# Contract phase: the reload schedule of the hidden activations over the five resident buffers, and the sync and scalar instruction streams that drive it

A Trainium2 kernel in raw Bass, reviewed for correctness before it was run.

## The reference

~~~python
import numpy as np
import jax
import jax.numpy as jnp
def _softmax(x, axis=-1):
    return jax.nn.softmax(x, axis=axis)
def _gelu(x):
    return jax.nn.gelu(x, approximate=True)
def _silu(x):
    return jax.nn.silu(x)
def _sigmoid(x):
    return jax.nn.sigmoid(x)
def _layernorm(x, axis=-1, eps=1e-05):
    m = jnp.mean(x, axis=axis, keepdims=True)
    v = jnp.var(x, axis=axis, keepdims=True)
    return (x - m) / jnp.sqrt(v + eps)
def _scatter_add(tgt, idx, src, axis=0):
    return tgt.at[idx].add(src)
def _segment_sum(src, seg, n):
    return jax.ops.segment_sum(src, seg, n)
kernel_name = 'mk_xattn_ffn_d1_seqx_r2_e6674e'
def setup_inputs(seed: int=0):
    np.random.seed(seed)
    _w = jnp.asarray
    def _rec_inputs():
        import jax
        import jax.numpy as jnp
        _rk = jax.random.key(seed)
        x = 7.22e-05 + 1 * jax.random.normal(jax.random.fold_in(_rk, 1), (4, 2048, 512), jnp.float32)
        _lenS = 2048 - jax.random.randint(jax.random.fold_in(_rk, 7), (4,), 0, max(1, 2048 // 4) + 1, jnp.int32)
        _lenS2 = 77 - jax.random.randint(jax.random.fold_in(_rk, 8), (4,), 0, max(1, 77 // 4) + 1, jnp.int32)
        _ctx_1024P = jax.random.normal(jax.random.fold_in(_rk, 11), (4, 16, 512), jnp.float32)
        _ctx_1024c = jax.random.dirichlet(jax.random.fold_in(_rk, 511), 0.3 * jnp.ones((16,), jnp.float32), (4, 77))
        _ctx_1024t = jnp.einsum('bsk,bkd->bsd', _ctx_1024c, _ctx_1024P)
        _ctx_1024t = _ctx_1024t * jax.lax.rsqrt(jnp.mean(jnp.square(_ctx_1024t)) + 1e-12) * 0.953939
        ctx_1024 = 4.13588e-05 + 0.999923 * (_ctx_1024t + 0.3 * jax.random.normal(jax.random.fold_in(_rk, 611), (4, 77, 512), jnp.float32))
        return (x, ctx_1024)
    x, ctx_1024 = _rec_inputs()
    def _L0_xattn_setup():
        import jax, jax.numpy as jnp
        import numpy as np
        N_HEADS = 16
        def _split(x, n_heads):
            b, s, d = x.shape
            return x.reshape(b, s, n_heads, d // n_heads).transpose(0, 2, 1, 3)
        key = jax.random.key(seed)
        k1, k2, k3, k4, k5 = jax.random.split(key, 5)
        B, S, D = (4, 1024, 512)
        q = jax.random.normal(k1, (B, S, D), dtype=jnp.float32)
        k = jax.random.normal(k2, (B, S, D), dtype=jnp.float32)
        v = jax.random.normal(k3, (B, S, D), dtype=jnp.float32)
        Wq = jax.random.normal(k4, (D, D), dtype=jnp.float32) * D ** (-0.5)
        Wo = jax.random.normal(k5, (D, D), dtype=jnp.float32) * D ** (-0.5)
        return {'q': q, 'k': k, 'v': v, 'Wq': Wq, 'Wo': Wo}
    _L0_xattn_all = _L0_xattn_setup()
    _L0_xattn_in = {k: v for k, v in _L0_xattn_all.items() if k in ('Wq', 'Wo')}
    del _L0_xattn_all
    def _L0_ffn_setup():
        import jax, jax.numpy as jnp
        import numpy as np
        QMAX = 127.0
        def _ste_round(v):
            return v + jax.lax.stop_gradient(jnp.round(v) - v)
        def _act_fake_quant(x, clip_factor):
            scale = jax.nn.sigmoid(clip_factor) * jnp.max(jnp.abs(x)) / QMAX
            return jnp.clip(_ste_round(x / scale), -QMAX - 1.0, QMAX) * scale
        def _weight_fake_quant(w):
            scale = jnp.max(jnp.abs(w), axis=1, keepdims=True) / QMAX
            return jnp.clip(_ste_round(w / scale), -QMAX - 1.0, QMAX) * scale
        key = jax.random.key(seed)
        k1, k2, k3, k4 = jax.random.split(key, 4)
        B, S, H, I = (8, 4096, 512, 1408)
        return {'x': jax.random.normal(k1, (B, S, H), dtype=jnp.float32), 'clip_x': jnp.full((1,), 4.0, dtype=jnp.float32), 'clip_down': jnp.full((1,), 4.0, dtype=jnp.float32), 'w_gate': jax.random.normal(k2, (I, H), dtype=jnp.float32) * 0.02, 'w_up': jax.random.normal(k3, (I, H), dtype=jnp.float32) * 0.02, 'w_down': jax.random.normal(k4, (H, I), dtype=jnp.float32) * 0.02}
    _L0_ffn_all = _L0_ffn_setup()
    _L0_ffn_in = {k: v for k, v in _L0_ffn_all.items() if k in ('clip_x', 'clip_down', 'w_gate', 'w_up', 'w_down')}
    del _L0_ffn_all
    return {'x': x, 'ctx_1024': ctx_1024, 'L0_xattn_Wq': _L0_xattn_in['Wq'], 'L0_xattn_Wo': _L0_xattn_in['Wo'], 'L0_ffn_clip_x': _L0_ffn_in['clip_x'], 'L0_ffn_clip_down': _L0_ffn_in['clip_down'], 'L0_ffn_w_gate': _L0_ffn_in['w_gate'], 'L0_ffn_w_up': _L0_ffn_in['w_up'], 'L0_ffn_w_down': _L0_ffn_in['w_down']}
def reference(x, ctx_1024, L0_xattn_Wq, L0_xattn_Wo, L0_ffn_clip_x, L0_ffn_clip_down, L0_ffn_w_gate, L0_ffn_w_up, L0_ffn_w_down):
    import jax
    import jax.numpy as jnp
    def _L0_xattn_ref(q, k, v, Wq, Wo):
        import jax, jax.numpy as jnp
        import numpy as np
        N_HEADS = 16
        def _split(x, n_heads):
            b, s, d = x.shape
            return x.reshape(b, s, n_heads, d // n_heads).transpose(0, 2, 1, 3)
        d_model = q.shape[-1]
        d_k = d_model // N_HEADS
        Q = _split(q @ Wq.T, N_HEADS)
        K = _split(k @ Wq.T, N_HEADS)
        V = _split(v @ Wq.T, N_HEADS)
        scores = jnp.einsum('bhqd,bhkd->bhqk', Q, K) / jnp.sqrt(jnp.asarray(d_k, Q.dtype))
        attn = jax.nn.softmax(scores, axis=-1)
        out = jnp.einsum('bhqk,bhkd->bhqd', attn, V)
        b, h, s, dk = out.shape
        out = out.transpose(0, 2, 1, 3).reshape(b, s, h * dk)
        return out @ Wo.T
    def _L0_ffn_ref(x, clip_x, clip_down, w_gate, w_up, w_down):
        import jax, jax.numpy as jnp
        import numpy as np
        QMAX = 127.0
        def _ste_round(v):
            return v + jax.lax.stop_gradient(jnp.round(v) - v)
        def _act_fake_quant(x, clip_factor):
            scale = jax.nn.sigmoid(clip_factor) * jnp.max(jnp.abs(x)) / QMAX
            return jnp.clip(_ste_round(x / scale), -QMAX - 1.0, QMAX) * scale
        def _weight_fake_quant(w):
            scale = jnp.max(jnp.abs(w), axis=1, keepdims=True) / QMAX
            return jnp.clip(_ste_round(w / scale), -QMAX - 1.0, QMAX) * scale
        xq = _act_fake_quant(x, clip_x[0])
        gate = jnp.einsum('bsh,ih->bsi', xq, _weight_fake_quant(w_gate))
        up = jnp.einsum('bsh,ih->bsi', xq, _weight_fake_quant(w_up))
        h = _act_fake_quant(jax.nn.silu(gate) * up, clip_down[0])
        return jnp.einsum('bsi,hi->bsh', h, _weight_fake_quant(w_down))
    x = x + _L0_xattn_ref(_layernorm(x, axis=-1), ctx_1024, ctx_1024, L0_xattn_Wq, L0_xattn_Wo)
    x = x + _L0_ffn_ref(_layernorm(x, axis=-1), L0_ffn_clip_x, L0_ffn_clip_down, L0_ffn_w_gate, L0_ffn_w_up, L0_ffn_w_down)
    return x
_drawn_inputs = setup_inputs
def setup_inputs(seed=0):
    import zlib
    import numpy as np
    out = dict(_drawn_inputs(seed))
    spreads = {}
    factors = {}
    for name, (base, spread) in spreads.items():
        noise = np.random.default_rng([zlib.crc32(name.encode()), seed]).standard_normal(out[name].shape)
        drawn = base * np.exp(spread * noise) if base else spread * noise
        out[name] = jnp.asarray(drawn.astype(out[name].dtype))
    for name, factor in factors.items():
        out[name] = (out[name] * factor).astype(out[name].dtype)
    return out
~~~

## The kernel before

This version passed the check below.

Parts that the change does not touch are left out, as marked.

~~~python
from contextlib import ExitStack
import numpy as np
import concourse.bass as bass
from concourse import mybir
P = 128
F32 = mybir.dt.float32
F32R = mybir.dt.float32r
BF16 = mybir.dt.bfloat16
I8 = mybir.dt.int8
ACT = mybir.ActivationFunctionType
ALU = mybir.AluOpType
AX = mybir.AxisListType
RMAX = bass.bass_isa.ReduceOp.max
BATCH, SEQ, D = 4, 2048, 512
KEYS = 77
HEADS = 16
DH = D // HEADS
INNER = 1408
EPS = 1e-5
QMAX = 127.0
KT = D // P
HG = P // DH
GROUPS = D // P
TOK = 512
TT = TOK // P
BLOCKS = BATCH * SEQ // TOK
BPB = SEQ // TOK
TILES = BLOCKS * TT
IT = INNER // P
SM_SCALE = float(DH) ** -0.5
HELD_FROM = 12
STEPS = 4 * BLOCKS
assert GROUPS == 4 and TT == 4 and BPB % 2 == 0 and BLOCKS % 2 == 0
def held(b, p):
    if b is None or b < HELD_FROM:
        return p
    return 2 + b - HELD_FROM if b < BLOCKS - 1 else 0
def after(eng, sem, n, cap=STEPS):
    if isinstance(n, int):
        if n <= 0:
            return
        n = min(n, cap)
    eng.wait_ge(sem, n)
class Chain:
    def __init__(self, eng, sem):
        self.eng, self.sem, self.n, self.base = eng, sem, 0, 0
    def step(self, ins):
        ins.then_inc(self.sem, 1)
        self.n += 1
        self.eng.wait_ge(self.sem, self.base + self.n)
    def enter_loop(self, u, per_turn):
        self.before, self.per = self.base + self.n, per_turn
# ... lines 53 to 56 left out
def xattn_ffn(nc, x, ctxT, WqT, WoT, clip_x, clip_down, w_gate, w_up, w_down, ident, headmask, negsel, out):
    dram = lambda n, s, dt: nc.dram_tensor(n, s, dt, kind="Internal").ap()
# ... lines 59 to 67 left out
    with ExitStack() as top:
        keep = lambda n, s, dt=F32: top.enter_context(nc.sbuf_tensor(n, s, dt))
# ... lines 70 to 79 left out
        with ExitStack() as ffn:
            keep2 = lambda n, s, dt=F32: ffn.enter_context(nc.sbuf_tensor(n, s, dt))
# ... lines 82 to 86 left out
def prepare(nc, ctxT, WqT, clip_x, clip_down, w_gate, w_up, w_down, ident, headmask,
            kbd_d, kst_d, v_d, gu_d, dn_d, id32, id16, wscale, dscale, clips, sig):
    NK = BATCH * KEYS
    with ExitStack() as st:
        sb = lambda n, s, dt=F32: st.enter_context(nc.sbuf_tensor(n, s, dt))
        ps = lambda n, s, dt=F32: st.enter_context(nc.psum_tensor(n, s, dt))
        sem = lambda n: st.enter_context(nc.semaphore(n))
# ... lines 94 to 120 left out
        NT = IT + (IT + 1) // 2
        with nc.Block() as block:
# ... lines 123 to 153 left out
            def _(act):
                act.wait_ge(in_c, 32)
                nc.scalar.activation(esig[:], clips[:], ACT.Exp, scale=-1.0).then_inc(s_esig, 1)
                for b in range(BATCH):
                    act.wait_ge(s_k, GROUPS + b + 1)
                    nc.scalar.activation(v[:, b].rearrange("k (g h r) -> k g h r", g=GROUPS, h=HG),
                                         kp[0:KEYS, (GROUPS + b) % 2].rearrange("k (g r h) -> k g h r", g=GROUPS, h=HG), ACT.Copy).then_inc(s_kev, 1)
                act.wait_ge(s_inv, 1)
                for t in range(2 * IT):
                    if t == IT:
                        act.wait_ge(s_inv, 2)
                    nc.scalar.activation(code[:, t], raw[:, t], ACT.Copy, scale=inv[:, t:t + 1]).then_inc(s_code, 1)
                act.wait_ge(s_inv, 3)
                for t in range(KT):
                    nc.scalar.activation(coded[:, t], rawd[:, t], ACT.Copy,
                                         scale=inv[:, 2 * IT + t:2 * IT + t + 1]).then_inc(s_code, 1)
            @block.vector
            def _(dve):
# ... lines 172 to 181 left out
                for n, (lo, hi, src, s_in) in enumerate(((0, IT, raw[:, 0:IT], in_g), (IT, 2 * IT, raw[:, IT:], in_u),
                                                         (2 * IT, 2 * IT + KT, rawd[:], in_d))):
                    dve.wait_ge(s_in, 16)
                    own.step(nc.vector.tensor_reduce(amax[:, lo:hi], src, AX.X, ALU.max, apply_absolute_value=True))
                    sc = dsc[:] if n == 2 else wscale[:, lo:hi]
                    own.step(nc.vector.tensor_scalar(sc, amax[:, lo:hi], 1.0 / QMAX, None, ALU.mult))
                    nc.vector.reciprocal(inv[:, lo:hi], sc).then_inc(s_inv, 1)
                for t in range(KT):
                    nc.vector.tensor_scalar(diag[:, t], id32[:], dsc[:, t:t + 1], None, ALU.mult).then_inc(s_diag, 1)
# ... lines 191 to 193 left out
                for n in range(NT):
                    dve.wait_ge(s_t, n + 1)
                    if n < IT:
                        nc.vector.tensor_copy(gut[:, :, 2 * P * n:2 * P * (n + 1)],
                                              tp[:, n % 3].rearrange("p (k c) -> p k c", k=KT)).then_inc(s_tev, 1)
                    else:
                        a = 2 * (n - IT)
                        w = min(2, IT - a)
                        nc.vector.tensor_copy(dnt[:, a:a + w], tp[:, n % 3, 0:w * D].rearrange("p (k c) -> p k c", c=D)).then_inc(s_tev, 1)
                    if n == 5:
                        dve.wait_ge(s_code, 2 * IT + KT)
                        nc.vector.tensor_copy(codedb[:], coded[:]).then_inc(s_codedb, 1)
                dve.wait_ge(s_ds, 1)
                own.step(nc.vector.tensor_copy(dscale[:], sp_[:]))
            @block.tensor
            def _(pe):
# ... lines 210 to 217 left out
                for b in range(BATCH):
                    pe.wait_ge(s_kev, 2 * GROUPS if b >= 1 else 2 * (GROUPS - 1))
                    if b >= 2:
                        pe.wait_ge(s_kev, 2 * GROUPS + b - 1)
# ... lines 222 to 257 left out
def attend(nc, x_t, WqT, WoT, negsel, kbd_d, kst_d, v_d, x1_d, id32, id16, mom):
    STK = 3 * DH + HEADS
    with ExitStack() as st:
        sb = lambda n, s, dt=F32: st.enter_context(nc.sbuf_tensor(n, s, dt))
        ps = lambda n, s, dt=F32: st.enter_context(nc.psum_tensor(n, s, dt))
        sem = lambda n: st.enter_context(nc.semaphore(n))
# ... lines 264 to 294 left out
        S = ps("a_S", [P, 4, 512])
        Q = ps("a_Q", [P, 512])
        O = ps("a_O", [P, 512])
        A = ps("a_A", [P, 512])
        DN = ps("a_DN", [P, 512])
        xa_in = [[sem(f"a_xa_in{p}{g}") for g in range(TT)] for p in range(2)]
        xr_in = [sem(f"a_xr_in{g}") for g in range(TT)]
        x1_out = [sem(f"a_x1_out{g}") for g in range(TT)]
        qst_in = [sem(f"a_qst_in{g}") for g in range(GROUPS)]
        kv_in = [sem(f"a_kv_in{p}") for p in range(2)]
        (kbd_in, w_in, c_in, m_in, w_split, consts, ve_rdy, r0_rdy, rs_rdy, normed, transposed, xnT_h, xnT_l,
         q_done, qT_h, qT_l, scored, m_scored, maxed, m_turned, mT_rdy, exped, valued, ln_done,
         rcp_rdy, att_rdy, aT_h, aT_l, projected, x1_rdy, mom_rdy, own_d, own_a) = (sem("a_" + n) for n in (
             "kbd_in", "w_in", "c_in", "m_in", "w_split", "consts", "ve_rdy", "r0_rdy", "rs_rdy", "normed",
             "transposed", "xnT_h", "xnT_l", "q_done", "qT_h", "qT_l", "scored", "m_scored", "maxed",
             "m_turned", "mT_rdy", "exped", "valued", "ln_done", "rcp_rdy", "att_rdy", "aT_h", "aT_l",
             "projected", "x1_rdy", "mom_rdy", "own_d", "own_a"))
        FIRST, LOOP_FROM = -12, 8
        TURNS = (BLOCKS - 6) // 2
        def run(engine, setup, slot, chain=None, per_turn=0, final=None):
            def one(u, k, looped):
                def item(lag):
                    return Item(u, k + lag) if looped or 0 <= k + lag < STEPS else None
                slot(u, k, item, looped)
            setup()
            for k in range(FIRST, LOOP_FROM):
                one(0, k, False)
            with engine.Fori(0, TURNS) as u:
                if chain:
                    chain.enter_loop(u, per_turn)
# ... lines 325 to 330 left out
            if final:
                final()
        with nc.Block() as block:
            @block.sync
            def _(sp):
# ... lines 336 to 345 left out
                def slot(u, k, item, looped):
                    if (n := item(-4)):
                        if not looped and n.n < 4:
                            sp.wait_ge(w_split, 4)
                        after(sp, x1_out[n.g], 16 * n.block, 1 << 30)
                        sp.dma_start(xr[:, n.g], x_t[n.block, n.g]).then_inc(xr_in[n.g], 16)
                    if k % 4 == 1 and (n := item(3)):
                        after(sp, valued, n.n - 4)
                        sp.dma_start(kst[0:3 * DH, n.par].bitcast(F32), kst_d[n.batch]).then_inc(kv_in[n.par], 16)
                        sp.dma_start(v[:, n.par], v_d[n.batch]).then_inc(kv_in[n.par], 16)
                    if (n := item(3)):
                        if not looped and n.n < 4:
                            sp.wait_ge(qT_l, n.n + 1)
                        else:
                            sp.wait_ge(scored, n.n - 3)
                        for row, part in enumerate((0, 1, 0)):
                            sp.dma_start(qst[DH * row:DH * (row + 1), n.g].bitcast(F32), qT[:, n.g % 2, part].bitcast(F32)
                                         ).then_inc(qst_in[n.g], 16)
                    if k % 4 == 0 and (n := item(0)):
                        sp.wait_ge(mT_rdy, n.block + 1)
                        sp.dma_start(qst[3 * DH:STK].rearrange("r g h n -> r (g h) n").bitcast(F32),
                                     mT[:].bitcast(F32).unsqueeze(1).to_broadcast([HEADS, HEADS, TOK])).then_inc(m_in, 16)
                    if (n := item(-7)):
                        sp.wait_ge(mom_rdy, n.n + 1)
                        sp.dma_start(x1_d[n.block, n.g], xr[:, n.g]).then_inc(x1_out[n.g], 16)
                    if (n := item(16)) and (looped or n.n >= 8):
                        after(sp, transposed, n.n - 7)
                        sp.dma_start(xa[:, n.par, n.g], x_t[n.block, n.g]).then_inc(xa_in[n.par][n.g], 16)
                    if k % 4 == 3 and (n := item(5)) and (looped or n.n > 0):
                        after(sp, m_scored, n.n)
                        sp.dma_start(kbd[:].bitcast(F32), kbd_d[n.batch]).then_inc(kbd_in, 16)
                def final():
                    for g in range(TT):
                        sp.wait_ge(x1_out[g], 16 * BLOCKS)
                run(sp, setup, slot, final=final)
            @block.gpsimd
# ... lines 382 to 388 left out
            def _(act):
                def setup():
                    nc.scalar.preload_act_table_set("natural_log_exp_and_others")
                    for n, w in enumerate((wq, wo)):
                        act.wait_ge(w_in, 16 * (n + 1))
                        nc.scalar.activation(w[:, 0], xr[:], ACT.Copy).then_inc(w_split, 1)
                def slot(u, k, item, looped):
                    done = item(-2)
                    if done:
# ... lines 398 to 400 left out
                        after(act, att_rdy, done.n)
                        nc.scalar.activation(rcp[:], lnd[:], ACT.Exp, scale=-1.0).then_inc(rcp_rdy, 1)
                    if (n := item(8)):
                        if n.g == 0:
                            act.wait_ge(rs_rdy, n.block + 1)
                        t = xa[:, n.par, n.g]
                        nc.scalar.activation(t, t, ACT.Identity, bias=nb[:, n.g:n.g + 1], scale=rs[:, n.g:n.g + 1]).then_inc(normed, 1)
                    if done:
                        act.wait_ge(att_rdy, done.n + 1)
                        nc.scalar.activation(aT[:, done.par, 0, done.g], att[:], ACT.Copy).then_inc(aT_h, 1)
                    if (n := item(4)):
                        after(act, qst_in[(n.g - 2) % 4], 16 * 3 * (n.block + (0 if n.g < 2 else 1)), 1 << 30)
                        act.wait_ge(q_done, n.n + 1)
                        nc.scalar.activation(qT[:, n.g % 2, 0], Q[:], ACT.Copy).then_inc(qT_h, 1)
                    if (n := item(-1)):
                        act.wait_ge(scored, n.n + 1)
                        nc.scalar.activation(pr[:], S[0:KEYS], ACT.Exp, scale=SM_SCALE).then_inc(exped, 1)
                    if k % 4 == 3 and (n := item(12)):
                        act.wait_ge(ve_rdy, n.block + 1)
                        nc.scalar.activation(lnv[:], ve[:], ACT.Ln).then_inc(own_a, 1)
                        act.wait_ge(own_a, n.block + 1)
                        nc.scalar.activation(r0[:], lnv[:], ACT.Exp, scale=-0.5).then_inc(r0_rdy, 1)
                    if (n := item(8)):
                        act.wait_ge(transposed, n.n + 1)
                        nc.scalar.activation(xnT[:, n.par, 0, :, P * n.g:P * (n.g + 1)],
                                             Q[:].rearrange("p (k t) -> p k t", k=KT), ACT.Copy).then_inc(xnT_h, 1)
                run(act, setup, slot)
            @block.vector
            def _(dve):
# ... lines 430 to 434 left out
                def slot(u, k, item, looped):
# ... lines 436 to 449 left out
                    if done:
                        dve.wait_ge(aT_h, done.n + 1)
                        nc.vector.tensor_tensor(aT[:, done.par, 1, done.g], att[:], aT[:, done.par, 0, done.g].bitcast(F32),
                                                ALU.subtract).then_inc(aT_l, 1)
                    if k % 4 == 0 and (n := item(0)):
                        after(dve, m_in, 16 * n.block, 1 << 30)
                        dve.wait_ge(m_turned, n.block + 1)
# ... lines 457 to 465 left out
                    if (n := item(-7)):
# ... lines 467 to 471 left out
                        nc.vector.tensor_copy(mom[:, n.block, n.g], mv1[:, n.g]).then_inc(mom_rdy, 1)
                    if new and new.g == 3:
                        after(dve, normed, new.n - 3)
                        dve.wait_ge(r0_rdy, new.block + 1)
# ... lines 476 to 495 left out
            def _(pe):
                def setup():
                    pe.wait_ge(consts, 3)
                def slot(u, k, item, looped):
                    if (n := item(4)):
                        if not looped:
                            pe.wait_ge(w_split, 2)
                        after(pe, xnT_h, n.n + 4)
# ... lines 504 to 513 left out
                    if now:
# ... lines 515 to 523 left out
                        mm.then_inc(scored, 1)
                    if k % 4 == 0 and (n := item(0)):
                        after(pe, maxed, n.n + 4)
                        after(pe, x1_rdy, n.n - 6)
# ... lines 528 to 530 left out
                    if (n := item(-6)):
                        if not looped:
                            pe.wait_ge(w_split, 4)
                        after(pe, aT_l, n.n - n.g + 4)
                        after(pe, x1_rdy, n.n)
                        if k % 4 == 0 and item(0):
                            pe.wait_ge(mT_rdy, item(0).block + 1)
                        ins = 0
# ... lines 539 to 572 left out
def expand(nc, x1_d, h_d, gu_d, dn_d, dn, h, hmax, mom, sig, wscale, id16):
    GU = 3
    with ExitStack() as st:
        sb = lambda n, s, dt=F32: st.enter_context(nc.sbuf_tensor(n, s, dt))
        ps = lambda n, s, dt=F32: st.enter_context(nc.psum_tensor(n, s, dt))
        sem = lambda n: st.enter_context(nc.semaphore(n))
        ve, lnv, r0, rt, rs, lo, hi = (sb("x_" + n, [P, TILES]) for n in ("ve", "lnv", "r0", "rt", "rs", "lo", "hi"))
        xmul = sb("x_mul", [P, TILES])
        xadd = sb("x_add", [P, TILES])
        gus = sb("x_gus", [P, 2 * IT])
        tmax, gmax, sx, inv = (sb("x_" + n, [P, 1]) for n in ("tmax", "gmax", "sx", "inv"))
        gu = sb("e_gu", [P, KT, 2 * INNER], BF16)
        x1 = sb("e_x1", [P, 2, TT, D])
        c8 = sb("e_c8", [P, 2, TT, D], I8)
        cb = sb("e_cb", [P, 2, TT, D], BF16)
        cT = sb("e_cT", [P, 2, KT, TOK], BF16)
        sg = sb("e_sg", [P, 2, TOK])
        hm = sb("e_hm", [P, 2, IT])
        G = ps("e_G", [P, GU, TOK])
        U = ps("e_U", [P, GU, TOK])
        T = ps("e_T", [P, 2, 2 * TOK], BF16)
        s_ve, s_r0, s_tmax, s_gmax, s_own, s_aown, s_scale, dn_in = (sem("x_" + n) for n in (
            "ve", "r0", "tmax", "gmax", "own", "aown", "scale", "dn_in"))
        x1_in = [sem(f"e_x1_in{p}") for p in range(2)]
        h_out = [sem(f"e_h_out{p}") for p in range(2)]
        coded, cast, turned, cT_rdy, gated, upped, silued, h_rdy, h_maxed, s_acc = (sem("e_" + n) for n in (
            "coded", "cast", "turned", "cT_rdy", "gated", "upped", "silued", "h_rdy", "h_maxed", "acc"))
        CHUNKS = ((0, 4), (4, 8), (8, IT))
        gu_in = [sem(f"e_gu_in{n}") for n in range(len(CHUNKS))]
        m4 = mom[:].rearrange("p b t m -> p (b t) m")
        mean, var, top, low = (m4[:, :, k] for k in range(4))
        gud = gu_d.rearrange("p (k s n) -> p k s n", k=KT, s=2)
        gus4 = gu[:].rearrange("p k (s n) -> p k s n", s=2)
        def bank_before(t):
            return GU if t >= GU else (IT - max(s for s in range(IT) if s % GU == t % GU)) + t
        def run(engine, blk):
            blk(0, 0)
            blk(0, 1)
            with engine.Fori(1, HELD_FROM // 2) as u:
                for p in range(2):
                    blk(u, p)
            for b in range(HELD_FROM, BLOCKS):
                blk(b // 2, b % 2)
        def number(u, p):
            return 2 * u + p if isinstance(u, int) else None
        def more(u, p):
            return number(u, p) != BLOCKS - 1
        def place(u, p):
            return held(number(u, p), p)
        with nc.Block() as block:
            @block.sync
            def _(sp):
                sp.dma_start(x1[:, 0], x1_d[0].rearrange("t p d -> p t d")).then_inc(x1_in[0], 16)
                for n, (a, z) in enumerate(CHUNKS):
                    for s in range(2):
                        sp.dma_start(gus4[:, :, s, P * a:P * z], gud[:, :, s, P * a:P * z]).then_inc(gu_in[n], 16)
                    if n == 0:
                        sp.dma_start(x1[:, 1], x1_d[1].rearrange("t p d -> p t d")).then_inc(x1_in[1], 16)
                sp.dma_start(dn[:].rearrange("p k n -> p (k n)"), dn_d).then_inc(dn_in, 16)
                def blk(u, p):
                    b = 2 * u + p
                    if number(u, p) is None or number(u, p) < BLOCKS - 2:
                        sp.wait_ge(coded, (b + 1) * TT)
                        sp.dma_start(x1[:, p], x1_d[b + 2].rearrange("t p d -> p t d")).then_inc(x1_in[p], 16)
                    if number(u, p) is None or number(u, p) < HELD_FROM:
                        for a, z in CHUNKS:
                            sp.wait_ge(h_rdy, b * IT + z)
                            sp.dma_start(h_d[b, :, TOK * a:TOK * z], h[:, p, a:z].rearrange("p t n -> p (t n)")).then_inc(h_out[p], 16)
                run(sp, blk)
                sp.wait_ge(dn_in, 16)
                for p in range(2):
                    sp.wait_ge(h_out[p], 16 * len(CHUNKS) * HELD_FROM // 2)
            @block.gpsimd
            def _(pool):
# ... lines 647 to 649 left out
            def _(act):
                def code(u, p, t):
                    b = 2 * u + p
                    if t == 0:
                        act.wait_ge(x1_in[p], 16 * (u + 1))
                        after(act, turned, b - 1, BLOCKS)
                    nc.scalar.activation(c8[:, p, t], x1[:, p, t], ACT.Identity, bias=xadd[:, bass.ds(b * TT + t, 1)],
                                         scale=xmul[:, bass.ds(b * TT + t, 1)]).then_inc(coded, 1)
                    if t == TT - 1:
                        act.wait_ge(coded, (b + 1) * TT)
                        nc.scalar.activation(cb[:, p], c8[:, p], ACT.Copy).then_inc(cast, 1)
                def blk(u, p):
                    b = 2 * u + p
                    for t in range(IT):
                        act.wait_ge(gated, b * IT + t + 1)
                        s = (p * IT + t) % 2
                        after(act, h_rdy, b * IT + t - 1, 1 << 30)
                        nc.scalar.activation(sg[:, s], G[:, t % GU], ACT.Silu, scale=gus[:, t:t + 1]).then_inc(silued, 1)
                        if more(u, p) and 1 <= t <= TT:
                            code(u + p, 1 - p, t - 1)
                act.wait_ge(s_ve, 1)
                nc.scalar.activation(lnv[:], ve[:], ACT.Ln).then_inc(s_aown, 1)
                act.wait_ge(s_aown, 1)
                nc.scalar.activation(r0[:], lnv[:], ACT.Exp, scale=-0.5).then_inc(s_r0, 1)
                act.wait_ge(s_scale, 1)
                for t in range(TT):
                    code(0, 0, t)
                run(act, blk)
            @block.vector
            def _(dve):
                own = Chain(dve, s_own)
                nc.vector.tensor_scalar(ve[:], var, EPS, None, ALU.add).then_inc(s_ve, 1)
                own.step(nc.vector.tensor_tensor(hi[:], top, mean, ALU.subtract))
                own.step(nc.vector.tensor_tensor(lo[:], mean, low, ALU.subtract))
                own.step(nc.vector.tensor_tensor(hi[:], hi[:], lo[:], ALU.max))
                dve.wait_ge(s_r0, 1)
                own.step(nc.vector.tensor_tensor(rt[:], r0[:], r0[:], ALU.mult))
                own.step(nc.vector.tensor_tensor(rt[:], rt[:], ve[:], ALU.mult))
                own.step(nc.vector.tensor_scalar(rt[:], rt[:], -0.5, 1.5, ALU.mult, ALU.add))
                own.step(nc.vector.tensor_tensor(rs[:], rt[:], r0[:], ALU.mult))
                own.step(nc.vector.tensor_tensor(hi[:], hi[:], rs[:], ALU.mult))
                nc.vector.tensor_reduce(tmax[:], hi[:], AX.X, ALU.max).then_inc(s_tmax, 1)
                dve.wait_ge(s_gmax, 1)
                own.step(nc.vector.tensor_scalar(sx[:], gmax[:], sig[:, 0:1], 1.0 / QMAX, ALU.mult, ALU.mult))
# ... lines 694 to 699 left out
                def take(u, p):
# ... lines 701 to 704 left out
                    ins.then_inc(cT_rdy, 1)
                def blk(u, p):
                    b = 2 * u + p
                    for t in range(IT):
                        dve.wait_ge(silued, b * IT + t + 1)
                        dve.wait_ge(upped, b * IT + t + 1)
                        if t == 0 and number(u, p) not in range(HELD_FROM, BLOCKS - 1):
                            stored = HELD_FROM // 2 if number(u, p) == BLOCKS - 1 else u
                            after(dve, h_out[place(u, p)], 16 * len(CHUNKS) * stored, 1 << 30)
                        s = (p * IT + t) % 2
                        nc.vector.scalar_tensor_tensor(out=h[:, place(u, p), t], in0=U[:, t % GU], scalar=gus[:, IT + t:IT + t + 1],
                                                       in1=sg[:, s], op0=ALU.mult, op1=ALU.mult).then_inc(h_rdy, 1)
                        if t > 0:
                            dve.wait_ge(h_rdy, b * IT + t)
                            nc.vector.tensor_reduce(hm[:, p, t - 1:t], h[:, place(u, p), t - 1], AX.X, ALU.max, apply_absolute_value=True)
                        if more(u, p) and t == 8:
                            take(u + p, 1 - p)
                    dve.wait_ge(h_rdy, b * IT + IT)
                    nc.vector.tensor_reduce(hm[:, p, IT - 1:IT], h[:, place(u, p), IT - 1], AX.X, ALU.max,
                                            apply_absolute_value=True).then_inc(h_maxed, 1)
                    dve.wait_ge(h_maxed, b + 1)
                    dve.wait_ge(s_acc, b + 1)
                    nc.vector.tensor_tensor(hmax[:], hmax[:], hm[:, p], ALU.max).then_inc(s_acc, 1)
                take(0, 0)
                run(dve, blk)
            @block.tensor
            def _(pe):
                def turn(u, p):
                    b = 2 * u + p
                    pe.wait_ge(cast, b + 1)
                    after(pe, cT_rdy, b, BLOCKS)
                    for k in range(KT):
                        for t in range(TT):
                            mm = nc.tensor.transpose(T[:, k // 2, TOK * (k % 2) + P * t:TOK * (k % 2) + P * (t + 1)],
                                                     cb[:, p, t, P * k:P * (k + 1)], id16[:])
                    mm.then_inc(turned, 1)
                def blk(u, p):
                    b = 2 * u + p
                    pe.wait_ge(cT_rdy, b + 1)
                    for t in range(IT):
                        if number(u, p) == 0:
                            for n, (a, z) in enumerate(CHUNKS):
                                if t == a:
                                    pe.wait_ge(gu_in[n], 32)
                        n = b * IT + t - bank_before(t) + 1
                        after(pe, silued, n, 1 << 30)
                        for k in range(KT):
                            mm = nc.tensor.matmul(G[:, t % GU], gu[:, k, P * t:P * (t + 1)], cT[:, p, k], start=(k == 0), stop=(k == KT - 1))
                        mm.then_inc(gated, 1)
                        after(pe, h_rdy, n, 1 << 30)
                        for k in range(KT):
                            mm = nc.tensor.matmul(U[:, t % GU], gu[:, k, INNER + P * t:INNER + P * (t + 1)], cT[:, p, k],
                                                  start=(k == 0), stop=(k == KT - 1))
                        mm.then_inc(upped, 1)
                        if more(u, p) and t == 7:
                            turn(u + p, 1 - p)
                turn(0, 0)
                run(pe, blk)
def contract(nc, h_d, x1_d, out_t, dn, h, hmax, sig, dscale):
    HELD = [(HELD_FROM - 1, (HELD_FROM - 1) % 2), (BLOCKS - 1, held(BLOCKS - 1, 1))] + [
        (b, held(b, b % 2)) for b in range(HELD_FROM, BLOCKS - 1)]
    NH = len(HELD)
    assert NH % 2 == 1 and [buf for _, buf in HELD[:2]] == [1, 0]
    with ExitStack() as st:
        sb = lambda n, s, dt=F32: st.enter_context(nc.sbuf_tensor(n, s, dt))
        ps = lambda n, s, dt=F32: st.enter_context(nc.psum_tensor(n, s, dt))
        sem = lambda n: st.enter_context(nc.semaphore(n))
        tmax, gmax, sh = (sb("h_" + n, [P, 1]) for n in ("tmax", "gmax", "sh"))
        hinv = sb("h_inv", [P, 1])
        dns = sb("h_dns", [P, D])
        c8 = sb("c_c8", [P, 2, IT, TOK], I8)
        cb = sb("c_cb", [P, 2, IT, TOK], BF16)
        x1 = sb("c_x1", [P, 2, TT, D])
        y = sb("c_y", [P, 2, TT, D])
        Y = ps("c_Y", [P, 2 * TT, D])
        s_tmax, s_gmax, s_hinv, s_own = (sem("h_" + n) for n in ("tmax", "gmax", "hinv", "own"))
        h_in = [sem(f"c_h_in{p}") for p in range(2)]
        x1_in = [sem(f"c_x1_in{p}") for p in range(2)]
        y_out = [sem(f"c_y_out{p}") for p in range(2)]
        coded, cast, downed, scaled, added = (sem("c_" + n) for n in ("coded", "cast", "downed", "scaled", "added"))
        CH = ((0, 6), (6, IT))
        LAST = BLOCKS // 2
        def block_of(u, p):
            k = 2 * u + p
            return HELD[k][0] if isinstance(u, int) and k < NH else k - NH
        def buffer_of(u, p):
            return HELD[2 * u + p][1] if isinstance(u, int) and 2 * u + p < NH else p
        with nc.Block() as block:
            @block.sync
            def _(sp):
                def load_x1(u, p):
                    sp.dma_start(x1[:, p], x1_d[block_of(u, p)].rearrange("t p d -> p t d")).then_inc(x1_in[p], 16)
                def load_h(u, p):
                    sp.wait_ge(coded, (2 * u + p - 1 if not isinstance(u, int) or 2 * u + p > NH + 1 else 2 * u + p - NH + 1) * len(CH))
                    sp.dma_start(h[:, p].rearrange("p t n -> p (t n)"), h_d[block_of(u, p)]).then_inc(h_in[p], 16)
                def store(u, p):
                    k = 2 * u + p
                    sp.wait_ge(added, (k + 1) * TT)
                    sp.dma_start(out_t[block_of(u, p)].rearrange("t p d -> p t d"), y[:, p]).then_inc(y_out[p], 16)
                    if not isinstance(u, int) or k + 2 < BLOCKS:
                        load_x1(u + 1, p)
                for k in range(2):
                    load_x1(0, k)
                load_h(2, 1)
                load_h(3, 0)
                for k in range(NH + 1):
                    store(k // 2, k % 2)
                    if k == NH - 1:
                        load_h(3, 1)
                with sp.Fori(3, LAST - 1) as u:
                    for p in range(2):
                        load_h(u + 1, p)
                        store(u, p)
                for p in range(2):
                    store(LAST - 1, p)
                for p in range(2):
                    sp.wait_ge(y_out[p], 16 * LAST)
            @block.gpsimd
            def _(pool):
                pool.wait_ge(s_tmax, 1)
                nc.gpsimd.partition_all_reduce(gmax[:], tmax[:], P, RMAX).then_inc(s_gmax, 1)
                def add(u, p):
                    k = 2 * u + p
                    pool.wait_ge(x1_in[p], 16 * (u + 1))
                    for t in range(TT):
                        pool.wait_ge(scaled, k * TT + t + 1)
                        nc.gpsimd.tensor_tensor(y[:, p, t], x1[:, p, t], y[:, p, t], ALU.add).then_inc(added, 1)
                add(0, 0)
                add(0, 1)
                with pool.Fori(1, LAST) as u:
                    for p in range(2):
                        add(u, p)
            @block.scalar
            def _(act):
                def blk(u, p):
                    k = 2 * u + p
                    if not isinstance(u, int) or k >= NH:
                        act.wait_ge(h_in[p], 16 * (u - (NH - 1) // 2 + p))
                    after(act, cast, (k - 1) * len(CH), 1 << 30)
                    for lo, hi in CH:
                        nc.scalar.activation(c8[:, p, lo:hi], h[:, buffer_of(u, p), lo:hi], ACT.Copy, scale=hinv[:, 0:1]).then_inc(coded, 1)
                act.wait_ge(s_hinv, 1)
                for k in range(NH + 1):
                    blk(k // 2, k % 2)
                with act.Fori(3, LAST) as u:
                    for p in range(2):
                        blk(u, p)
            @block.vector
            def _(dve):
                def to_bf16(u, p):
                    k = 2 * u + p
                    after(dve, downed, (k - 1) * TT, 1 << 30)
                    for n, (lo, hi) in enumerate(CH):
                        dve.wait_ge(coded, k * len(CH) + n + 1)
                        nc.vector.tensor_copy(cb[:, p, lo:hi], c8[:, p, lo:hi]).then_inc(cast, 1)
                def scale(u, p):
                    k = 2 * u + p
                    after(dve, y_out[p], 16 * u, 1 << 30)
                    for t in range(TT):
                        dve.wait_ge(downed, k * TT + t + 1)
                        nc.vector.tensor_tensor(y[:, p, t], Y[:, TT * p + t], dns[:], ALU.mult).then_inc(scaled, 1)
                own = Chain(dve, s_own)
                nc.vector.tensor_reduce(tmax[:], hmax[:], AX.X, ALU.max).then_inc(s_tmax, 1)
                dve.wait_ge(s_gmax, 1)
                own.step(nc.vector.tensor_scalar(sh[:], gmax[:], sig[:, 1:2], 1.0 / QMAX, ALU.mult, ALU.mult))
                nc.vector.reciprocal(hinv[:], sh[:]).then_inc(s_hinv, 1)
                own.step(nc.vector.tensor_scalar(dns[:], dscale[:], sh[:, 0:1], None, ALU.mult))
                to_bf16(0, 0)
                to_bf16(0, 1)
                scale(0, 0)
                to_bf16(1, 0)
                scale(0, 1)
                to_bf16(1, 1)
                scale(1, 0)
                with dve.Fori(2, LAST) as u:
                    to_bf16(u, 0)
                    scale(u - 1, 1)
                    to_bf16(u, 1)
                    scale(u, 0)
                scale(LAST - 1, 1)
            @block.tensor
            def _(pe):
                def blk(u, p):
                    k = 2 * u + p
                    pe.wait_ge(cast, (k + 1) * len(CH))
                    for t in range(TT):
                        after(pe, scaled, (k - 2) * TT + t + 1, 1 << 30)
                        for j in range(IT):
                            mm = nc.tensor.matmul(Y[:, TT * p + t], cb[:, p, j, P * t:P * (t + 1)], dn[:, j],
                                                  start=(j == 0), stop=(j == IT - 1))
                        mm.then_inc(downed, 1)
                blk(0, 0)
                blk(0, 1)
                with pe.Fori(1, LAST) as u:
                    for p in range(2):
                        blk(u, p)
def kernel(x, ctx_1024, L0_xattn_Wq, L0_xattn_Wo, L0_ffn_clip_x, L0_ffn_clip_down, L0_ffn_w_gate, L0_ffn_w_up, L0_ffn_w_down):
    import concourse.bacc as bacc
    from concourse.bass_utils import run_bass_kernel_spmd
    WqT = np.asarray(L0_xattn_Wq).T.reshape(D, GROUPS, HG, DH).transpose(0, 1, 3, 2).reshape(D, D)
    headmask = np.tile(np.eye(HG, dtype=np.float32), (DH, 1))
# ... lines 906 to 914 left out
    args = [nc.dram_tensor(n, a.shape, mybir.dt.from_np(a.dtype), kind="ExternalInput").ap() for n, a in arrays.items()]
    args.append(nc.dram_tensor("out_0", (BATCH, SEQ, D), F32, kind="ExternalOutput").ap())
    xattn_ffn(nc, *args)
    r = run_bass_kernel_spmd(nc, [arrays], core_ids=[0])
    return r.results[0]["out_0"]
~~~

## The change

The down-projection phase begins with five hidden-activation blocks still held in SBUF and must fetch the other eleven from DRAM. The change makes all five `h` buffers a rotating ring, so that each buffer is refilled as soon as the scalar engine has coded its block and loads run up to five blocks ahead instead of two. Block order and buffer choice become the Python tables `ORDER` and `BUFFER`, and each ring slot gets its own `h_in` semaphore. The sync and scalar streams are fully unrolled, with one regular body in place of prologue, loop and epilogue.

~~~diff
--- before.py
+++ after.py
@@ -763,9 +763,10 @@
 def contract(nc, h_d, x1_d, out_t, dn, h, hmax, sig, dscale):
     HELD = [(HELD_FROM - 1, (HELD_FROM - 1) % 2), (BLOCKS - 1, held(BLOCKS - 1, 1))] + [
         (b, held(b, b % 2)) for b in range(HELD_FROM, BLOCKS - 1)]
     NH = len(HELD)
-    assert NH % 2 == 1 and [buf for _, buf in HELD[:2]] == [1, 0]
+    ORDER = [b for b, _ in HELD] + list(range(BLOCKS - NH))
+    BUFFER = [HELD[k % NH][1] for k in range(BLOCKS)]
     with ExitStack() as st:
         sb = lambda n, s, dt=F32: st.enter_context(nc.sbuf_tensor(n, s, dt))
         ps = lambda n, s, dt=F32: st.enter_context(nc.psum_tensor(n, s, dt))
         sem = lambda n: st.enter_context(nc.semaphore(n))
@@ -777,47 +778,30 @@
         x1 = sb("c_x1", [P, 2, TT, D])
         y = sb("c_y", [P, 2, TT, D])
         Y = ps("c_Y", [P, 2 * TT, D])
         s_tmax, s_gmax, s_hinv, s_own = (sem("h_" + n) for n in ("tmax", "gmax", "hinv", "own"))
-        h_in = [sem(f"c_h_in{p}") for p in range(2)]
+        h_in = [sem(f"c_h_in{n}") for n in range(NH)]
         x1_in = [sem(f"c_x1_in{p}") for p in range(2)]
         y_out = [sem(f"c_y_out{p}") for p in range(2)]
         coded, cast, downed, scaled, added = (sem("c_" + n) for n in ("coded", "cast", "downed", "scaled", "added"))
         CH = ((0, 6), (6, IT))
         LAST = BLOCKS // 2
-        def block_of(u, p):
-            k = 2 * u + p
-            return HELD[k][0] if isinstance(u, int) and k < NH else k - NH
-        def buffer_of(u, p):
-            return HELD[2 * u + p][1] if isinstance(u, int) and 2 * u + p < NH else p
         with nc.Block() as block:
             @block.sync
             def _(sp):
-                def load_x1(u, p):
-                    sp.dma_start(x1[:, p], x1_d[block_of(u, p)].rearrange("t p d -> p t d")).then_inc(x1_in[p], 16)
-                def load_h(u, p):
-                    sp.wait_ge(coded, (2 * u + p - 1 if not isinstance(u, int) or 2 * u + p > NH + 1 else 2 * u + p - NH + 1) * len(CH))
-                    sp.dma_start(h[:, p].rearrange("p t n -> p (t n)"), h_d[block_of(u, p)]).then_inc(h_in[p], 16)
-                def store(u, p):
-                    k = 2 * u + p
-                    sp.wait_ge(added, (k + 1) * TT)
-                    sp.dma_start(out_t[block_of(u, p)].rearrange("t p d -> p t d"), y[:, p]).then_inc(y_out[p], 16)
-                    if not isinstance(u, int) or k + 2 < BLOCKS:
-                        load_x1(u + 1, p)
-                for k in range(2):
-                    load_x1(0, k)
-                load_h(2, 1)
-                load_h(3, 0)
-                for k in range(NH + 1):
-                    store(k // 2, k % 2)
-                    if k == NH - 1:
-                        load_h(3, 1)
-                with sp.Fori(3, LAST - 1) as u:
-                    for p in range(2):
-                        load_h(u + 1, p)
-                        store(u, p)
-                for p in range(2):
-                    store(LAST - 1, p)
+                def load_x1(k):
+                    sp.dma_start(x1[:, k % 2], x1_d[ORDER[k]].rearrange("t p d -> p t d")).then_inc(x1_in[k % 2], 16)
+                load_x1(0)
+                load_x1(1)
+                for k in range(BLOCKS + 2):
+                    if k < BLOCKS - NH:
+                        sp.wait_ge(coded, (k + 1) * len(CH))
+                        sp.dma_start(h[:, BUFFER[k]].rearrange("p t n -> p (t n)"), h_d[ORDER[k + NH]]).then_inc(h_in[k % NH], 16)
+                    if k >= 2:
+                        sp.wait_ge(added, (k - 1) * TT)
+                        sp.dma_start(out_t[ORDER[k - 2]].rearrange("t p d -> p t d"), y[:, k % 2]).then_inc(y_out[k % 2], 16)
+                        if k < BLOCKS:
+                            load_x1(k)
                 for p in range(2):
                     sp.wait_ge(y_out[p], 16 * LAST)
             @block.gpsimd
             def _(pool):
@@ -835,21 +819,16 @@
                     for p in range(2):
                         add(u, p)
             @block.scalar
             def _(act):
-                def blk(u, p):
-                    k = 2 * u + p
-                    if not isinstance(u, int) or k >= NH:
-                        act.wait_ge(h_in[p], 16 * (u - (NH - 1) // 2 + p))
-                    after(act, cast, (k - 1) * len(CH), 1 << 30)
+                act.wait_ge(s_hinv, 1)
+                for k in range(BLOCKS):
+                    if k >= NH:
+                        act.wait_ge(h_in[k % NH], 16 * (k // NH))
+                    if k >= 2:
+                        act.wait_ge(cast, (k - 1) * len(CH))
                     for lo, hi in CH:
-                        nc.scalar.activation(c8[:, p, lo:hi], h[:, buffer_of(u, p), lo:hi], ACT.Copy, scale=hinv[:, 0:1]).then_inc(coded, 1)
-                act.wait_ge(s_hinv, 1)
-                for k in range(NH + 1):
-                    blk(k // 2, k % 2)
-                with act.Fori(3, LAST) as u:
-                    for p in range(2):
-                        blk(u, p)
+                        nc.scalar.activation(c8[:, k % 2, lo:hi], h[:, BUFFER[k], lo:hi], ACT.Copy, scale=hinv[:, 0:1]).then_inc(coded, 1)
             @block.vector
             def _(dve):
                 def to_bf16(u, p):
                     k = 2 * u + p
~~~

## The check

The check is the build for the chip, then a run in the instruction-level simulator with its race detector on. The run must end, and the outputs must be finite and agree with the reference within bounds. The ways it can end:

A. it passes
B. a data race: two accesses to the same memory (SBUF, PSUM or DRAM) that nothing orders, a PSUM bank conflict among them
C. a semaphore race: a wait that different increments can meet, or an increment or clear that is not ordered with a wait and can change what the wait sees
D. deadlock or hang: instructions wait on each other for ever, whether the build finds the cycle, the simulator stops, or the run times out
E. NaN or inf turns up in an output or on the way
F. wrong values: finite, but they differ from the reference by more than the check allows
G. a read of memory that was never written or still holds another tile's data, or an access out of bounds
H. the build refuses the kernel: no space, an operand or instruction that the hardware rules do not allow, or a check of the builder such as low-precision accumulation
I. the chip stops the program with an error

## The review, before the run

With `BLOCKS` = 16 and `HELD_FROM` = 12, `HELD` is (11,1), (15,0), (12,2), (13,3), (14,4), so `NH` = 5. `ORDER` is 11, 15, 12, 13, 14, 0..10: sixteen distinct blocks. `BUFFER` repeats 1, 0, 2, 3, 4. The removed assertion protected the old parity mapping, which no longer exists.

**h ring, the riskiest place.** Iteration k < 11 loads `h_d[ORDER[k + NH]]` into `BUFFER[k]`, and scalar step k+5 reads `BUFFER[k+5]`, the same buffer. The largest index is `ORDER[15]`, in range.
- Refill against the old reader: `sp.wait_ge(coded, (k + 1) * len(CH))` means both chunks of step k have been read. Only the scalar engine increments `coded`, twice per step and in order.
- Fill against the new reader: `act.wait_ge(h_in[k % NH], 16 * (k // NH))`. Step 5 wants 16 from load 0, step 10 wants 32 after load 5, and step 15 wants 48 after load 10. Step 9 wants 16 on slot 4 from load 4, and step 14 wants 32 after load 9.
- Two loads on one semaphore never overlap. Load k+5 waits for step k+5 to be coded, and that step waited for load k. This closes the shared-semaphore hazard described in the Trainium skill's "DMA: Bandwidth & Descriptors".
- Buffers 2 to 4 were already indexed by `held` in `expand`, so `h` has five. Their earlier vector-engine reads precede the first refill through `s_tmax`, `s_gmax`, `s_hinv` and `coded`, the chain that buffers 0 and 1 already relied on.
- Only blocks 0..10 are fetched from DRAM. `expand` stores blocks 0..11 and sync waits on `h_out` before leaving, so those bytes are written.

**c8 and cb.** Scalar step k waits for `cast` at (k−1)·2, which is the cast of step k−2, the last reader of `c8[:, k % 2]`. Steps 0 and 1 need no wait. The vector and tensor sides are unchanged.

**x1 and y.** Iteration k stores step k−2 after `added` reaches (k−1)·4, then loads x1 for step k into the freed half. Loads for k = 0..15 give eight per parity, and pool waits for 16·(u+1). Stores run for k = 2..17, again eight per parity. This matches `scale`, which waits for `y_out[p]` at 16·u, and the final wait at 16·8. A store and the next x1 load touch different tensors.

**Deadlock.** Sync mixes `coded` and `added` waits in one order, so this deserves the least trust.
- `scale(k)` needs store k−2, which sync issues in iteration k behind `coded` ≥ 2(k+1).
- The vector engine runs `to_bf16(k+1)` before `scale(k)`, so step k is already coded by then. `added` for step k−2 needs only `scale(k-2)`, which is earlier.
- `to_bf16(k)` needs load k−5. That load sits behind store k−8, and the vector engine has passed `scale(k-2)` by then.
- Scalar step k needs the cast of k−2 and load k−5, both earlier.
- At the tail, iterations 11..15 have no `coded` wait, and iterations 16 and 17 only store. No cycle appears.

**Unchanged or trivial.** PSUM bank use and `start`/`stop` flags are untouched. The removed `block_of` and `buffer_of` have no remaining user. Three more semaphores in this scope are few against the 256 on the core, of which some are reserved. SBUF allocation is the same. The remaining loops on pool, vector and tensor carry no cross-engine barrier; trip counts already differed between engines before the change.

**Numerics.** The same blocks meet the same scales, rounding and matmuls, and the DRAM destination follows `ORDER[k - 2]`. Residual and hidden block both come from `ORDER[k]`, so they agree.

Every suspicion is closed by a wait whose count matches.

A 0.95, B 0.015, C 0.005, D 0.012, E 0.002, F 0.006, G 0.004, H 0.005, I 0.001

Forecast: A.

## The result

The version passed the check.

## Which parts matter

Each of these was run through the same check:

- the change without its part at lines 781 to 781 (from `h_in = [sem(f"c_h_in{p}") for p in range(2)]`) of the kernel before: was refused by the build ("IndexError: list index out of range /   line 896, in kernel: xattn_ffn(nc, *args) /   line 86, in xattn_ffn: contract(nc, h_d, x1_d, out_t, dn, h, hmax, sig, dscale)")

## Why

The version passed, and each reuse in the new schedule is closed by a wait whose count matches.

**The five-slot `h` ring.** `HELD` uses buffers 1, 0, 2, 3, 4, and `BUFFER = [HELD[k % NH][1] for k in range(BLOCKS)]` repeats them with period five. The load in sync iteration k therefore fills the buffer that scalar steps k and k+5 read.
- The old reader comes first because of `sp.wait_ge(coded, (k + 1) * len(CH))`. Only the scalar engine raises `coded`, twice per step and in order, so 2(k+1) means both chunks of step k were read. A count of `k * len(CH)` would let the load overwrite the block still being coded (not run).
- The new reader comes after because of `act.wait_ge(h_in[k % NH], 16 * (k // NH))`. Steps 5 to 9 want 16, steps 10 to 14 want 32, and step 15 wants 48. Slot 0 gets loads 0, 5 and 10, which is exactly 48.

**One semaphore per slot.** Loads now run ahead, so several can be in flight at once. The Trainium skill's "DMA: Bandwidth & Descriptors" says that two transfers in flight on one semaphore can meet a threshold before the first has fully landed, and asks for one semaphore per in-flight slot.

Here load k+5 waits until step k+5 has been coded, and that step waited for load k. Two loads on one slot's semaphore never overlap.

The run without the part at line 781 keeps two semaphores in the list. It was refused with "IndexError: list index out of range". That shows that two entries are too few for the index `k % NH`; it says nothing of the waits. Two semaphores indexed by parity, with counts to match, would build but let loads k and k+2 share one while both are in flight (not run).

**`c8` halves.** `act.wait_ge(cast, (k - 1) * len(CH))` means the cast of step k−2, the last reader of `c8[:, k % 2]`, is done. This is the threshold the old `after(...)` call had, which also skipped steps 0 and 1.

**`x1` and `y`.** Sync runs k from 0 to 17 and stores step k−2 from k = 2 on, after `sp.wait_ge(added, (k - 1) * TT)`. Pool has then read that `x1` half, so `load_x1(k)` may refill it. Each parity gets eight stores, which meets the final `sp.wait_ge(y_out[p], 16 * LAST)` of 128. A loop over `range(BLOCKS)` would give seven per parity and leave that wait unmet for ever (not run).

**Sync's single order.** In iteration k the load's `coded` wait stands before the store of step k−2, and `scale` of step k waits for that store. The vector engine runs `to_bf16` of step k+1 before `scale` of step k, so step k has already been coded and sync can pass.

Pool's add for step k−2 also needs the `x1` load of that step. That load was issued in sync iteration k−2 or before the loop, ahead of the store that waits for the add. No wait depends on a later instruction of its own chain.

**Values.** The residual load, the hidden load and the store all go through `ORDER`, so block, residual and destination agree. `ORDER` holds 11, 15, 12, 13, 14 and then 0 to 10, each block once. The eleven reloaded blocks are among the twelve that `expand` stored.

What the evidence does not settle: no run removes a wait or shifts a count, so the need for each rests on reading. No timing is shown, so whether the deeper prefetch saves time is open.

## On a chip

The pass says nothing of speed: whether loads really get several blocks ahead on a chip is not shown by anything printed here. For correctness, the partial semaphore increments of concurrent DMAs are met in the code by full multiples of 16 on a semaphore per ring slot; no chip run is shown.

## The review in hindsight

The forecast was right. The step that decided it was "Load k+5 waits for step k+5 to be coded, and that step waited for load k", which shows that a ring slot never has two loads in flight. Together with the `coded` wait before each refill and the listed thresholds for steps 5, 9, 10, 14 and 15, it closes both the buffer reuse and the semaphore reuse.

The deadlock part has one small gap. It says "`added` for step k−2 needs only `scale(k-2)`, which is earlier". Pool also waits there: `pool.wait_ge(x1_in[p], 16 * (u + 1))`, so `added` needs the `x1` load of step k−2 too. Sync issues that load in iteration k−2, or before the loop for the first two steps, ahead of the store in iteration k. The conclusion stands, but that edge belonged in the list because sync is both the waiter and the supplier.

## What to carry to other kernels

When a double buffer becomes a ring of N, check that everything indexed by slot grew with it: here the semaphore list left at two made the build fail with an index error. Then, where each load is awaited by a threshold of its own, as here, show that the second load on a slot's semaphore cannot start before the first has been waited for, since the Trainium skill warns that overlapping DMAs on one semaphore can meet such a threshold early. When one queue carries loads and stores under several waits, list every supplier of each awaited count, including loads that the same queue issues.
